# A change to a kernel

A Trainium2 kernel in raw Bass. Each change is traced through the code before it is run; then its result is given, and at the end why.

## The inputs

From the reference program:

~~~python
kernel_name = 'mk_gps_d1_gnn_r8_47cd07'
~~~

The reference program's inputs, by name, type and shape:

~~~text
x: float32 [6250, 256]
src: int32 [106250]
dst: int32 [106250]
edge_attr_256: float32 [106250, 256]
L0_gnn_weights: float32 [512, 256]
L0_gnn_h_bias: float32 [256]
L0_mix_w_qkv: float32 [256, 768]
L0_mix_b_qkv: float32 [768]
L0_mix_kln_g: float32 [32]
L0_mix_kln_b: float32 [32]
L0_mix_vln_g: float32 [32]
L0_mix_vln_b: float32 [32]
L0_mix_w1: float32 [256, 256]
L0_mix_b1: float32 [256]
L0_mix_w2: float32 [256, 256]
L0_mix_b2: float32 [256]
L0_ffn_Wr: float32 [256, 8]
L0_ffn_br: float32 [8]
L0_ffn_W1: float32 [8, 256, 512]
L0_ffn_b1: float32 [8, 512]
L0_ffn_W2: float32 [8, 512, 256]
L0_ffn_b2: float32 [8, 256]
L0_ffn_gamma: float32 [256]
L0_ffn_beta: float32 [256]
~~~

## The kernel

This version passes the check below. Parts that the changes do not touch are left out, as marked.

~~~python
from contextlib import ExitStack
import concourse.bass as bass
from concourse import mybir
ALU = mybir.AluOpType
ACT = mybir.ActivationFunctionType
AX = mybir.AxisListType.X
F32 = mybir.dt.float32
F32R = mybir.dt.float32r
F16 = mybir.dt.float16
I32 = mybir.dt.int32
U32 = mybir.dt.uint32
ds = bass.ds
P = 128
N = 6250
D = 256
E = 106250
KC = D // P
TN = 125
NT = N // TN
CN = 2 * TN
NC = NT // 2
CW = 256
GT = 10
HT = GT // 2
GE = P * GT
NG = -(-E // GE)
LAST = E - GE
W = 128
PASSES = -(-N // W)
NPAD = PASSES * W + W
HEADS = 8
HC = D // HEADS
GR = 2 * HEADS
EX = 8
F = 512
FC = 2 * F // P
EPS = 1e-5
CAPACITY = float(-(-N * 5 // (4 * EX)))
BLK = 10
GAP = 12000
MASKED = 1.0e6
def fin(it, back=0):
    return it + 3 - back
def wait_past(eng, semaphore, value):
    if not (isinstance(value, int) and value <= 0):
        eng.wait_ge(semaphore, value)
def gps_layer(nc, x, src_l, dst_l, edges, wgnn, hbias, w_qkv, wq_t, b_qkv, bq_l, kln_g, kln_b, vln_g, vln_b,
              w1, b1_l, w2, b2, wr, br, fw1, fb1_l, fw2, fb2, gamma, beta, out):
    ctx = ExitStack()
    with ctx:
        def alloc(stack):
            return lambda name, shape, dt=F32: stack.enter_context(nc.sbuf_tensor(name, shape, dt))
        def sem(name):
            return ctx.enter_context(nc.semaphore(name))
        table = nc.dram_tensor("xn_table", [N, 2 * D], F16, kind="Internal").ap()
        base_d = nc.dram_tensor("base_rows", [CN + N, D], F32, kind="Internal").ap()
        deg_d = nc.dram_tensor("deg_row", [1, N], F32, kind="Internal").ap()
# ... lines 58 to 82 left out
        src_sb = sbe("src_sb", [P, NG * GT], I32)
        idx = sbe("idx", [P, 2 * GT], I32)
        gmin = sbe("gmin", [P, NG])
        bcol = sbe("bcol", [NG, 1])
# ... lines 87 to 138 left out
        rst = sbn("rst", [TN, 2, 2])
# ... lines 140 to 184 left out
        bank = [ctx.enter_context(nc.psum_tensor(f"bank{b}", [P, 512], F32)) for b in range(8)]
# ... lines 186 to 188 left out
        zero_blk = acc_y[:, :, :].rearrange("p c n -> p (c n)").rearrange("p (b n) -> p b n", b=NT // BLK)
        dst_i = e32[:, :, :].rearrange("p k d -> p (k d)")[:, 0:NG * GT].bitcast(I32)
        rel_tmp = e32[:, :, :].rearrange("p k d -> p (k d)")[:, NG * GT:2 * NG * GT]
        rel_g = rel[:, :].rearrange("p (g k) -> p g k", k=GT)
        slots = [range(0, HT), range(HT, GT)]
        def wide(ap, n, m):
            return ap.unsqueeze(2).broadcast_to([ap.shape[0], n, m])
        s_dst, s_src, s_wkv, s_par, s_w2 = (sem(f"s_{n}") for n in ("dst", "src", "wkv", "par", "w2"))
        s_x = [sem(f"s_x{b}") for b in range(NT // BLK)]
        s_st, s_mv, s_ps, s_r1, s_xn, s_hi16, s_lo16, s_zero = (sem(f"s_{n}") for n in (
# ... lines 199 to 203 left out
        s_gat = [[sem(f"s_gat{u}{h}") for h in range(2)] for u in range(2)]
        s_idx, s_carry, s_fl, s_flx, s_tp, s_flt, s_pj, s_acc, s_dacc = (sem(f"s_{n}") for n in (
            "idx", "carry", "fl", "flx", "tp", "flt", "pj", "acc", "dacc"))
        s_hot, s_ehi, s_hot16, s_elo, s_edge, s_seg = ([sem(f"s_{n}{h}") for h in range(2)] for n in (
            "hot", "ehi", "hot16", "elo", "edge", "seg"))
# ... lines 209 to 216 left out
        s_pass, s_sums, s_pz, s_br, s_carry_v = (sem(f"s_{n}") for n in ("pass", "sums", "pz", "br", "carry_v"))
        s_dg, s_rw, s_hc, s_np, s_na, s_nd, s_y, s_fs, s_fv, s_sdn, s_rst, s_r2, s_mean = (
            sem(f"s_{n}") for n in ("dg", "rw", "hc", "np", "na", "nd", "y", "fs", "fv", "sdn", "rst", "r2", "mean"))
        s_bl, s_ft, s_fx = ([sem(f"s_{n}{u}") for u in range(2)] for n in ("bl", "ft", "fx"))
        s_rd, s_rp, s_ra, s_rm, s_top = (sem(f"s_{n}") for n in ("rd", "rp", "ra", "rm", "top"))
# ... lines 222 to 229 left out
        PAIRS_KV, PAIRS_MIX, PAIRS_REST = NT // 2, NC // 2, (NG - NT - 2 * (NC // 2) - 4) // 2
        G_MIX = NT + 2
        G_ODD = G_MIX + 2 * PAIRS_MIX
        G_REST = G_ODD + 2
        def schedule(eng, body, between, last=None):
            with eng.Fori(0, PAIRS_KV) as i:
                for u in range(2):
                    body(i * 2 + u, u, i, kv=i * 2 + u)
            between(0)
            for u in range(2):
                body(NT + u, u, NT // 2)
                between(1 + u)
            with eng.Fori(0, PAIRS_MIX) as i:
                for u in range(2):
                    body(i * 2 + (G_MIX + u), u, i + G_MIX // 2, mix=i * 2 + u)
            body(G_ODD, 0, G_ODD // 2, mix=NC - 1)
            body(G_ODD + 1, 1, G_ODD // 2, put=NC - 1)
            with eng.Fori(0, PAIRS_REST - 1) as i:
                for u in range(2):
                    body(i * 2 + (G_REST + u), u, i + G_REST // 2)
            for u in range(2):
                (last or body)(NG - 2 + u, u, NG // 2 - 1, ahead=u == 0)
        def general(eng, body, start=None, epilogue=None, last=None):
            eng.wait_ge(s_rel, 1)
            ok = eng.value_load(ok_i[0:1, 0:1], min_val=0, max_val=1)
            with eng.If(ok < 1):
                with eng.Fori(1, PASSES) as k:
                    if start is not None:
                        start(k)
                    with eng.Fori(0, NG // 2 - 1) as i:
                        for u in range(2):
                            body(k * NG + (i * 2 + u), u, k * (NG // 2) + i, g=i * 2 + u)
                    for u in range(2):
                        (last or body)(k * NG + (NG - 2 + u), u, k * (NG // 2) + (NG // 2 - 1), g=NG - 2 + u, ahead=u == 0)
                if epilogue is not None:
                    epilogue(NG * PASSES)
            if epilogue is not None:
                with eng.Else():
                    epilogue(NG)
        def chunks(eng, step):
            for c in range(2):
                step(c, c, 0)
            with eng.Fori(1, NC // 2 - 1) as i:
                for u in range(2):
                    step(i * 2 + u, u, i)
            for c in range(NC - 3, NC):
                step(c, c % 2, c // 2)
        @block.sync
        def _(sp):
            sp.dma_start(e32[:, :, :].rearrange("p k d -> p (k d)")[:, 0:NG * GT].bitcast(I32), dst_l).then_inc(s_dst, 16)
            for b in range(NT // BLK):
                rows = x[b * BLK * TN:(b + 1) * BLK * TN, :].rearrange("(t p) d -> p t d", p=TN)
                for a, z in ((0, 112), (112, TN)):
                    sp.dma_start(x_all[a:z, b * BLK:(b + 1) * BLK, :], rows[a:z]).then_inc(s_x[b], 16)
            sp.dma_start(src_sb[:, :], src_l).then_inc(s_src, 16)
            for c in range(KC):
                for j in range(2):
# ... lines 287 to 302 left out
            for b in range(NT // BLK):
                sp.wait_ge(s_lo16, b + 1)
                rows = table[b * BLK * TN:(b + 1) * BLK * TN, :].rearrange("(t p) d -> p t d", p=TN)
                o = (b % 2) * BLK
                for a, z in ((0, 112), (112, TN)):
                    sp.dma_start(rows[a:z], gring[a:z, o:o + BLK, :]).then_inc(s_tab[b % 2], 16)
            sp.wait_ge(s_wsplit, 2)
            sp.dma_start(w2_sb, w2.rearrange("(c p) d -> p c d", p=P)).then_inc(s_w2, 16)
            sp.wait_ge(s_rel, 1)
            def load_group(it, u, pair, start, kv, mix):
                rows = edges[ds(start, GE), :].rearrange("(p k) d -> p k d", k=GT)
                if kv is not None:
                    xr = x[ds(kv * TN, TN), :]
                if mix is not None:
                    xr = x[ds(mix * CN, CN), :].rearrange("(t p) d -> p t d", p=TN)
                for h in range(2):
                    part = rows[:, h * HT:(h + 1) * HT, :]
                    sp.wait_ge(s_elo[h], fin(it, 1))
                    sp.dma_start(e32[:, h * HT:(h + 1) * HT, :], part).then_inc(s_e[u][h], 16)
# ... lines 322 to 327 left out
            def body(it, u, pair, kv=None, mix=None, g=None, ahead=True, put=None):
                load_group(it, u, pair, (it if g is None else g) * GE, kv, mix)
            def last(it, u, pair, g=None, ahead=True):
                load_group(it, u, pair, (NG - 2) * GE if u == 0 else LAST, None, None)
            def between(step):
                if step == 2:
                    sp.wait_ge(s_xst, NT + 2)
            schedule(sp, body, between, last)
# ... lines 336 to 342 left out
            def fetch(c, u, i):
                rows = base_d[ds(c * CN + CN, CN), :].rearrange("(t p) d -> p t d", p=TN)
                wait_past(sp, s_bl[u], i * 32)
                for a, z in ((0, 112), (112, TN)):
                    sp.dma_start(x2[a:z, ds(c * 2, 2), :], rows[a:z]).then_inc(s_bl[u], 16)
            fetch(0, 0, 0)
            fetch(1, 1, 0)
            with sp.Fori(1, NC // 2) as i:
                for u in range(2):
                    fetch(i * 2 + u, u, i)
# ... lines 353 to 367 left out
            def store(c, u, i):
                rows = out[ds(c * CN, CN), :].rearrange("(t p) d -> p t d", p=TN)
                sp.wait_ge(s_res[u], i + 1)
                sp.dma_start(rows, res[:, u, :, :]).then_inc(s_out[u], 16)
            with sp.Fori(0, NC // 2) as i:
                for u in range(2):
                    store(i * 2 + u, u, i)
# ... lines 375 to 378 left out
        def _(pool):
# ... lines 380 to 398 left out
            def small(b):
                pool.wait_ge(s_mv, BLK * (b + 1))
                pool.tensor_scalar(ve[:, :], mvs[:, :, 1], EPS, None, ALU.add).then_inc(s_ps, 1)
                if b:
                    pool.wait_ge(s_r1, b)
                pool.tensor_scalar(nm[:, :], mvs[:, :, 0], -1.0, None, ALU.mult).then_inc(s_ps, 1)
                pool.wait_ge(s_ps, 3 * b + 2)
                pool.tensor_tensor(r1[:, ds(b * BLK, BLK)], ve[:, :], half[:, :], ALU.pow).then_inc(s_ps, 1)
                pool.wait_ge(s_ps, 3 * b + 3)
                pool.tensor_tensor(nmr1[:, ds(b * BLK, BLK)], nm[:, :], r1[:, ds(b * BLK, BLK)],
                                   ALU.mult).then_inc(s_r1, 1)
            def zero(b):
                pool.wait_ge(s_lo16, b + 1)
                pool.memset(zero_blk[:, ds(b, 1), :] if not isinstance(b, int) else zero_blk[:, b:b + 1, :],
                            0.0).then_inc(s_zero, 1)
            pool.wait_ge(s_const, 10)
# ... lines 415 to 421 left out
            def body(it, u, pair, kv=None, mix=None, g=None, ahead=True, put=None):
                pool.wait_ge(s_idx, fin(it))
                pool.sem_inc(s_carry, 1)
                for k in range(u * GT, (u + 1) * GT):
                    pool.indirect_dma_start(
                        out=gring[:, k, :], out_offset=None, in_=table,
                        in_offset=bass.IndirectOffsetOnAxis(ap=idx[:, k:k + 1], axis=0),
                    ).then_inc(s_gat[u][k % GT // HT], 16)
            with pool.Fori(0, NG // 2) as i:
                for u in range(2):
                    body(i * 2 + u, u, i)
            general(pool, body)
            pool.sem_inc(s_r2, 4)
            pool.wait_ge(s_sums, 1)
            def scales(c, u, i):
                pool.wait_ge(s_rst, c + 1)
                pool.tensor_copy(r2[:, ds(c * 2, 2)], rst[:, u, :]).then_inc(s_r2, 1)
                pool.tensor_tensor(nmr2[:, ds(c * 2, 2)], nmn[:, u, :], rst[:, u, :], ALU.mult).then_inc(s_r2, 1)
            scales(0, 0, 0)
            with pool.Fori(0, NC // 2) as i:
                for u in range(2):
                    scales(i * 2 + (1 + u), 1 - u, i)
            pool.wait_ge(s_top, 1)
            pool.memset(halfx[:, :], -0.5).then_inc(s_hc, 1)
            pool.wait_ge(s_hc, 1)
            pool.wait_ge(s_b2w, 1)
            pool.wait_ge(s_fb, 16 * 6)
            def residual(c, u, i):
                pool.wait_ge(s_xl2[u], i * 2 + 2)
                wait_past(pool, s_od[u], i)
                pool.tensor_tensor(xlb[:, u, :, :], xl[:, u, :, :], b2w[:, :].unsqueeze(1).broadcast_to([TN, 2, D]),
                                   ALU.add).then_inc(s_xlb[u], 1)
            def step(c, u, i):
                if not (isinstance(c, int) and c + 1 >= NC):
                    residual(c + 1, 1 - u, i + u)
                wait_past(pool, s_res[u], i)
                pool.tensor_tensor(xb[:, u, :, :], x2[:, ds(c * 2, 2), :], berow[:, :].unsqueeze(1).broadcast_to([TN, 2, D]),
                                   ALU.add).then_inc(s_xb[u], 1)
                pool.wait_ge(s_vx, c * 2 + 2)
                wait_past(pool, s_bnx, c)
                pool.tensor_tensor(rx[:, u, :], vex[:, u, :], halfx[:, :], ALU.pow).then_inc(s_rx, 1)
                pool.wait_ge(s_rx, c + 1)
                pool.tensor_tensor(bnx[:, u, :], nmx[:, u, :], rx[:, u, :], ALU.mult).then_inc(s_bnx, 1)
            residual(0, 0, 0)
            chunks(pool, step)
        @block.scalar
        def _(act):
            def copy(o, i):
                return nc.scalar.activation(o, i, ACT.Copy)
# ... lines 471 to 498 left out
            def flush(it, u):
                act.wait_ge(s_seg[1], fin(it, 1))
                act.wait_ge(s_tp, fin(it, 2))
                act.wait_ge(s_pj, fin(it, 2))
                copy(fl[:, :], ps_seg[1 - u][:, D:2 * D]).then_inc(s_fl, 1)
                copy(fl_t[:, 0:KC, :], ps_seg[1 - u][:, 0:D].rearrange("p (c n) -> p c n", c=KC)).then_inc(s_flx, 1)
            def flush_t(it):
                act.wait_ge(s_tp, fin(it, 1))
                copy(fl_t[:, KC:, :], ps_t[:, 0:D].rearrange("p (c n) -> p c n", c=KC)).then_inc(s_flt, 1)
            def epilogue(it):
                flush(it, 0)
                flush_t(it)
            def prepare(it, u, pair, h):
                act.wait_ge(s_e[u][h], 16 * (pair + 1))
                act.wait_ge(s_edge[h], fin(it, 1))
                copy(e_hi[:, h * HT:(h + 1) * HT, :], e32[:, h * HT:(h + 1) * HT, :]).then_inc(s_ehi[h], 1)
            def prepare16(it, h):
                act.wait_ge(s_hot[h], fin(it))
                act.wait_ge(s_seg[h], fin(it, 1))
                act.wait_ge(s_edge[1], fin(it, 1))
                copy(s16[:, h * HT:(h + 1) * HT, :], s32[:, h * HT:(h + 1) * HT, :].bitcast(F32)).then_inc(s_hot16[h], 1)
            def first_half(it, pair):
                prepare(it, 0, pair, 0)
                prepare16(it, 0)
            def body(it, u, pair, kv=None, mix=None, g=None, ahead=True, put=None):
# ... lines 524 to 569 left out
                if ahead:
                    prepare16(it + 1, 0)
            def between(step):
                if step == 2:
                    nc.scalar.activation(tab_in[:, 2:3], tab_in[:, 0:1], ACT.Gelu)
                    act.wait_ge(s_c, 3)
                    copy(m_hi[:, :, :], p_sb[:, :, :]).then_inc(s_ca, 1)
            first_half(0, 0)
            schedule(act, body, between)
            general(act, body, lambda k: first_half(k * NG, k * (NG // 2)), epilogue)
            act.wait_ge(s_sums, 1)
            act.wait_ge(s_nd, 2)
            nc.scalar.activation(degs[:, 1, :], degs[:, 0, :], ACT.Sqrt).then_inc(s_na, 1)
            def stage(c, u, i):
                act.wait_ge(s_ft[u], i + 1)
                copy(y_st[:, u, :, :], acc_y[:, :, ds(c * CN, CN)]).then_inc(s_y, 1)
            def deviation(c, u):
                act.wait_ge(s_fv, c * 2 + 1)
                nc.scalar.activation(sdn[:, u, :], ven[:, u, :], ACT.Sqrt).then_inc(s_sdn, 1)
            stage(0, 0, 0)
            with act.Fori(0, NC // 2) as i:
                for u in range(2):
                    stage(i * 2 + (1 + u), 1 - u, i + u)
                    deviation(i * 2 + u, u)
            deviation(NC - 1, 0)
            act.wait_ge(s_rd, 5)
            nc.scalar.activation(rt[0:1, 2, :], rt[0:1, 1, :], ACT.Exp, bias=rs[0:1, 1:2]).then_inc(s_ra, 1)
            act.wait_ge(s_rd, 16)
            nc.scalar.activation(rt[0:1, 9, :], rt[0:1, 8, :], ACT.Exp, bias=rs[0:1, 5:6]).then_inc(s_ra, 1)
            act.wait_ge(s_rd, 21)
            nc.scalar.activation(rt[0:1, 12, 0:2], rt[0:1, 11, 0:2], ACT.Exp, bias=rs[0:1, 8:9]).then_inc(s_ra, 1)
            for j in range(2):
                act.wait_ge(s_fw1[j], 16)
                copy(fw1_hi[:, :, j * F:(j + 1) * F], fw1_st[:, j, :, :]).then_inc(s_w1h, 1)
            for j in range(2):
                act.wait_ge(s_w2s, j + 1)
                copy(fw2_hi[:, j * (FC // 2):(j + 1) * (FC // 2), :], fw2_st[:, j, :, :]).then_inc(s_w2h, 1)
            act.wait_ge(s_fb, 16 * 6)
            def rows(c, u, i):
                wait_past(act, s_xlb[u], i)
                wait_past(act, s_xtp[u], i)
                for j in range(2):
                    nc.scalar.activation(xl[:, u, j, :], x2[:, ds(c * 2 + j, 1), :], ACT.Identity, bias=nmr2[:, ds(c * 2 + j, 1)],
                                         scale=r2[:, ds(c * 2 + j, 1)]).then_inc(s_xl2[u], 1)
            def rows_hi(c, u, i):
                act.wait_ge(s_xtp[u], i + 1)
                copy(xf_hi[:, :, 0:CN], ps_xt[:, 0:KC * CN].rearrange("p (c n) -> p c n", c=KC)).then_inc(s_xfh, 1)
            def hidden(c, u, i):
                for q in range(FC // 2):
                    act.wait_ge(s_g1, c * (FC // 2) + (q + 1))
                    if not (isinstance(c, int) and c == 0):
                        act.wait_ge(s_hl, c * (FC // 2) + (q + 1 - FC // 2))
                    for f in range(2 * q, 2 * q + 2):
                        nc.scalar.activation(h32[:, f, :], bank[q][:, (f % 2) * CW:(f % 2 + 1) * CW], ACT.Gelu,
                                             bias=fb1c[:, f:f + 1]).then_inc(s_ge, 1)
                    act.wait_ge(s_ge, c * FC + (2 * q + 2))
                    wait_past(act, s_g2[u], i)
                    copy(h_hi[:, u, 2 * q:2 * q + 2, :], h32[:, 2 * q:2 * q + 2, :]).then_inc(s_hh, 1)
            def normed(c, u, i):
                act.wait_ge(s_bnx, c + 1)
                wait_past(act, s_out[u], i * 16)
                for j in range(2):
                    nc.scalar.activation(res[:, u, j, :], o_sb[:, u, j, :], ACT.Identity, bias=bnx[:, u, j:j + 1],
                                         scale=rx[:, u, j:j + 1]).then_inc(s_rn[u], 1)
            def step(c, u, i):
                fixed = isinstance(c, int)
                if not (fixed and c + 2 >= NC):
                    rows(c + 2, u, i + 1)
                if not (fixed and c + 1 >= NC):
                    hidden(c + 1, 1 - u, i + u)
                if not (fixed and c + 2 >= NC):
                    rows_hi(c + 2, u, i + 1)
                if not (fixed and c == 0):
                    normed(c - 1, 1 - u, i + (u - 1))
            rows(0, 0, 0)
            rows_hi(0, 0, 0)
            rows(1, 1, 0)
            hidden(0, 0, 0)
            rows_hi(1, 1, 0)
            chunks(act, step)
            normed(NC - 1, (NC - 1) % 2, NC // 2)
        @block.tensor
        def _(pe):
# ... lines 653 to 674 left out
            def products(hi, lo):
                return ((hi[0], hi[1]), (hi[0], lo[1]), (lo[0], hi[1]))
            def transposes(it):
                pe.wait_ge(s_fl, fin(it, 1))
                pe.wait_ge(s_flt, fin(it, 2))
                for c in range(KC):
                    mm = pe.transpose(ps_t[:, c * W:(c + 1) * W], fl[:, c * P:(c + 1) * P], ident[:, :])
                mm.then_inc(s_tp, 1)
            def project(it):
                pe.wait_ge(s_flx, fin(it, 1))
                pe.wait_ge(s_flt, fin(it, 1))
                pe.wait_ge(s_acc, fin(it, 2))
                for o in range(KC):
                    for c in range(4):
                        mm = pe.matmul(ps_y[:, o * W:(o + 1) * W], lhsT=wg[:, c, o * P:(o + 1) * P], rhs=fl_t[:, c, :],
                                       start=c == 0, stop=c == 3)
                mm.then_inc(s_pj, 1)
            def epilogue(it):
                transposes(it)
                project(it)
            def edge_part(it, u, h):
                pe.wait_ge(s_hot[h], fin(it))
                pe.wait_ge(s_ehi[h], fin(it))
                if h == 1:
                    pe.wait_ge(s_hot16[0], fin(it))
                    pe.wait_ge(s_hot16[1], fin(it))
                    pe.wait_ge(s_dacc, fin(it, 1))
                    for k in range(GT):
                        pe.matmul(ps_deg[0:1, 0:W], lhsT=ones16[:, :], rhs=s16[:, k, :], start=k == 0, stop=k == GT - 1)
                if h == 0:
                    pe.wait_ge(s_flx, fin(it, 2))
# ... lines 706 to 708 left out
                for k in slots[h]:
                    mm = pe.matmul(ps_seg[u][:, D:2 * D], lhsT=s32[:, k, :], rhs=e_lo[:, k, :], start=False, stop=k == GT - 1, skip_group_check=True)
                mm.then_inc(s_edge[h], 1)
            def x_part(it, u, pair, h):
                pe.wait_ge(s_hot16[h], fin(it))
                pe.wait_ge(s_gat[u][h], (pair + 1) * (16 * HT))
                for k in slots[h]:
                    for j in range(2):
                        for c in range(KC):
                            mm = pe.matmul(ps_seg[u][:, c * W:(c + 1) * W], lhsT=gring[:, u * GT + k, j * D + c * P:j * D + (c + 1) * P],
                                           rhs=s16[:, k, :], start=False, stop=k == GT - 1 and j == 1, skip_group_check=True)
                mm.then_inc(s_seg[h], 1)
            def accumulate():
                for h in range(KC):
                    mm = pe.matmul(ps_acc[:, h * P:(h + 1) * P], lhsT=kvn[:, D + h * P:D + (h + 1) * P], rhs=kvn[:, h * P:(h + 1) * P],
                                   start=False, stop=True, skip_group_check=True)
                mm.then_inc(s_kva, 1)
            def body(it, u, pair, kv=None, mix=None, g=None, ahead=True, put=None):
# ... lines 727 to 772 left out
                x_part(it, u, pair, 1)
            def between(step):
                if step == 0:
                    pe.wait_ge(s_kvn, NT + 2)
                    accumulate()
                if step == 1:
                    pe.wait_ge(s_c, 1)
                    for h in range(KC):
                        mm = pe.matmul(ps_kv[:, h * D:(h + 1) * D], lhsT=kv_t[:, h, :], rhs=w1_sb[:, h, :], start=True, stop=True)
                    mm.then_inc(s_cp, 1)
                if step == 2:
                    pe.wait_ge(s_c, 2)
                    pe.wait_ge(s_xlo, NT + 2)
                    for o in range(KC):
                        for c in range(KC):
                            pe.matmul(ps_xt[:, o * D:(o + 1) * D], lhsT=wq_sb[:, c, o * P:(o + 1) * P], rhs=p_sb[:, c, :], start=c == 0, stop=c == KC - 1)
                    for f in range(KC):
                        for c in range(KC):
                            mm = pe.matmul(ps_acc[:, f:f + 1], lhsT=p_sb[:, c, f * P:(f + 1) * P], rhs=bq[:, c:c + 1], start=c == 0, stop=c == KC - 1)
                    mm.then_inc(s_cp, 1)
                    pe.wait_ge(s_c, 6)
                    pe.wait_ge(s_ca, 2)
            schedule(pe, body, between)
            general(pe, body, epilogue=epilogue)
            pe.wait_ge(s_sums, 1)
            pe.wait_ge(s_dg, 32)
            pe.transpose(ps_t[0:TN, 0:NT], deg_t[:, :], ident[0:NT, 0:NT]).then_inc(s_np, 1)
            pe.sem_inc(s_ft[0], 1)
            pe.sem_inc(s_ft[1], 1)
            ps_mean = ps_kv
            pe.wait_ge(s_nd, 1)
            for c in range(KC):
                pe.matmul(ps_mean[0:1, c * P:(c + 1) * P], lhsT=zcol[:, :], rhs=ones[:, :], start=c == 0, stop=True, skip_group_check=True)
            def rows(c, u, i):
                pe.wait_ge(s_y, c + 1)
                pe.wait_ge(s_fx[u], i * 2 + 2)
                for j in range(2):
                    for o in range(KC):
                        mm = pe.transpose(bank[u][0:TN, j * D + o * P:j * D + (o + 1) * P], y_st[:, u, o, j * TN:(j + 1) * TN], ident[:, :])
                mm.then_inc(s_ft[u], 1)
            def mean(c, u):
                pe.wait_ge(s_rst, c + 1)
                for j in range(2):
                    mm = pe.matmul(ps_mean[0:1, 0:D], lhsT=rst[:, u, j:j + 1], rhs=x2[:, ds(c * 2 + j, 1), :], start=False, stop=True, skip_group_check=True)
                mm.then_inc(s_mean, 1)
            rows(0, 0, 0)
            with pe.Fori(0, NC // 2) as i:
                for u in range(2):
                    rows(i * 2 + (1 + u), 1 - u, i + u)
                    mean(i * 2 + u, u)
            mean(NC - 1, 0)
            pe.wait_ge(s_rd, 1)
            pe.matmul(ps_t[0:1, 0:1], lhsT=nsum[:, :], rhs=ones[0:TN, 0:1], start=True, stop=True).then_inc(s_rp, 1)
            pe.wait_ge(s_rd, 2 + 1)
            for c in range(KC):
                mm = pe.matmul(ps_xt[:, c:c + 1], lhsT=mrow[0:1, c * P:(c + 1) * P], rhs=ones[0:1, 0:1], start=True, stop=True)
            mm.then_inc(s_rp, 1)
            pe.wait_ge(s_rm, 1)
            pe.wait_ge(s_rw, 32)
            for c in range(KC):
                mm = pe.matmul(ps_t[0:1, 0:EX], lhsT=mean_c[:, c:c + 1], rhs=wr_sb[:, c, :], start=c == 0, stop=c == KC - 1)
            mm.then_inc(s_rp, 1)
            pe.wait_ge(s_top, 2)
            pe.matmul(ps_y[:, 0:2], lhsT=ones[0:1, :], rhs=rt[0:1, 13, 0:2], start=True, stop=True).then_inc(s_bp, 1)
            pe.wait_ge(s_w2s, 4)
            for j in range(2):
# ... lines 839 to 841 left out
            def turn(c, u, i):
                pe.wait_ge(s_xl2[u], i * 2 + 2)
                wait_past(pe, s_xfl, c)
                for j in range(2):
                    for o in range(KC):
                        mm = pe.transpose(ps_xt[:, o * CN + j * TN:o * CN + (j + 1) * TN], xl[:, u, j, o * P:(o + 1) * P], ident[0:TN, 0:TN])
                mm.then_inc(s_xtp[u], 1)
            def first(c, u, i):
                pe.wait_ge(s_xfh, c + 1)
                pe.wait_ge(s_xfl, c + 1)
                for f in range(FC):
                    q = f // 2
                    if f % 2 == 0 and not (isinstance(c, int) and c == 0):
                        pe.wait_ge(s_ge, c * FC + (2 * q + 2 - FC))
                    ops = [(a[:, k, f * P:(f + 1) * P], b[:, k, :]) for k in range(KC) for a, b in products((fw1_hi, xf_hi), (fw1_lo, xf_lo))]
                    for n, (a, b) in enumerate(ops):
                        mm = pe.matmul(bank[q][:, (f % 2) * CW:(f % 2 + 1) * CW], lhsT=a, rhs=b, start=n == 0, stop=n == len(ops) - 1)
                    if f % 2:
                        mm.then_inc(s_g1, 1)
            def second(c, u, i):
                pe.wait_ge(s_hh, c * (FC // 2) + FC // 2)
                pe.wait_ge(s_hl, c * (FC // 2) + FC // 2)
                wait_past(pe, s_od[u], i)
                for j in range(2):
                    ops = [(a[:, u, f, j * TN:(j + 1) * TN], b[:, f, :]) for f in range(FC) for a, b in products((h_hi, fw2_hi), (h_lo, fw2_lo))]
                    for n, (a, b) in enumerate(ops):
                        mm = pe.matmul(ps_o[u][0:TN, j * D:(j + 1) * D], lhsT=a, rhs=b, start=n == 0, stop=n == len(ops) - 1)
                mm.then_inc(s_g2[u], 1)
            def step(c, u, i):
                fixed = isinstance(c, int)
                if not (fixed and c + 1 >= NC):
                    first(c + 1, 1 - u, i + u)
                if not (fixed and c + 2 >= NC):
                    turn(c + 2, u, i + 1)
                second(c, u, i)
# ... lines 877 to 881 left out
            pe.wait_ge(s_b2w, 1)
            chunks(pe, step)
        @block.vector
        def _(v):
            for s in (s_idx, s_hot[0], s_hot[1], s_elo[0], s_elo[1], s_xlo, s_xc, s_ve, s_kvn, s_hlo, s_b1, s_bs):
                v.sem_inc(s, 2)
            v.sem_inc(s_acc, 1)
# ... lines 889 to 891 left out
            v.memset(brow[:, :], 0).then_inc(s_br, 1)
            def stats(b):
                v.wait_ge(s_x[b], 32)
                if b:
                    v.wait_ge(s_mv, BLK * b)
                for j in range(BLK):
                    v.bn_stats(st6[:, j, :], x_all[:, b * BLK + j, :]).then_inc(s_st, 1)
                if b:
                    v.wait_ge(s_r1, b)
                for j in range(BLK):
                    v.wait_ge(s_st, b * BLK + j + 1)
                    v.bn_aggr(mvs[:, j, :], st6[:, j, :]).then_inc(s_mv, 1)
            def low(b):
                o = (b % 2) * BLK
                v.wait_ge(s_hi16, b + 1)
                v.tensor_tensor(gring[0:TN, o:o + BLK, D:2 * D], x_all[:, b * BLK:(b + 1) * BLK, :], gring[0:TN, o:o + BLK, 0:D],
                                ALU.subtract).then_inc(s_lo16, 1)
            v.wait_ge(s_dst, 16)
            v.tensor_copy(rel[:, :], dst_i).then_inc(s_d, 1)
            v.wait_ge(s_d, 1)
            v.tensor_reduce(gmin[:, :], rel_g, AX, ALU.min).then_inc(s_d, 1)
            v.wait_ge(s_dp, 1)
            v.tensor_reduce(bcol[:, :], ps_t[0:NG, 0:P], AX, ALU.min).then_inc(s_d, 1)
            v.wait_ge(s_d, 3)
            v.tensor_scalar(bcol_w[:, :], ones[0:NG, :], bcol[:, 0:1], None, ALU.mult).then_inc(s_d, 1)
            v.wait_ge(s_dp, 2)
            v.tensor_copy(bwide[:, :], ps_y[:, 0:NG]).then_inc(s_d, 1)
            stats(0)
            stats(1)
            v.wait_ge(s_d, 5)
            v.tensor_tensor(rel_g, rel_g, wide(bwide[:, :], NG, GT), ALU.subtract).then_inc(s_d, 1)
            v.wait_ge(s_d, 6)
            v.scalar_tensor_tensor(rel_tmp, rel[:, :], MASKED / 10, rel[:, :], ALU.is_lt, ALU.mult).then_inc(s_d, 1)
            v.wait_ge(s_d, 7)
            v.tensor_reduce(okc[:, 0:1], rel_tmp, AX, ALU.max).then_inc(s_d, 1)
            stats(2)
            low(0)
            v.wait_ge(s_dp, 3)
            v.tensor_reduce(okc[0:1, 1:2], ps_t[0:1, 0:P], AX, ALU.max).then_inc(s_d, 1)
            v.wait_ge(s_d, 9)
            v.tensor_scalar(okc[0:1, 2:3], okc[0:1, 1:2], float(W), None, ALU.is_lt).then_inc(s_d, 1)
            v.wait_ge(s_d, 10)
            v.tensor_copy(ok_i[:, :], okc[0:1, 2:3]).then_inc(s_d, 1)
            v.wait_ge(s_dp, 4)
            v.tensor_scalar(okc[:, 3:4], ps_xt[:, 0:1], -1.0, 1.0, ALU.mult, ALU.add).then_inc(s_d, 1)
            v.wait_ge(s_d, 12)
            v.tensor_scalar(gmin[:, :], bwide[:, :], okc[:, 3:4], None, ALU.mult).then_inc(s_d, 1)
            v.wait_ge(s_d, 13)
            v.tensor_tensor(rel_g, rel_g, wide(gmin[:, :], NG, GT), ALU.add).then_inc(s_d, 1)
            v.tensor_tensor(bwide[:, :], bwide[:, :], gmin[:, :], ALU.subtract).then_inc(s_d, 1)
            v.wait_ge(s_d, 15)
            v.wait_ge(s_br, 1)
            v.tensor_copy(brow[0:1, 1:NG + 1], bwide[0:1, :]).then_inc(s_rel, 1)
            for b in range(3, NT // BLK):
                low(b - 2)
                stats(b)
            low(NT // BLK - 2)
            low(NT // BLK - 1)
            v.wait_ge(s_iota, 1)
            v.tensor_copy(iota[:, :], iota_i[:, :]).then_inc(s_iota, 1)
            v.wait_ge(s_wkv, 16 * 6)
            wv = wstage[:, :, :].rearrange("p c (g e) -> p (c g) e", e=HC)
            v.tensor_reduce(wmean[:, :], wv, AX, ALU.add).then_inc(s_wprep, 1)
            v.wait_ge(s_wprep, 1)
            v.scalar_tensor_tensor(wv, wide(wmean[:, :], KC * GR, HC), -1.0 / HC, wv, ALU.mult, ALU.add).then_inc(s_wprep, 1)
            bv = bkv[:, :].rearrange("p (g e) -> p g e", e=HC)
            v.tensor_reduce(lnst[:, 0, :], bv, AX, ALU.add).then_inc(s_wprep, 1)
            v.wait_ge(s_wprep, 3)
            v.scalar_tensor_tensor(bv, wide(lnst[:, 0, :], GR, HC), -1.0 / HC, bv, ALU.mult, ALU.add).then_inc(s_wprep, 1)
            v.wait_ge(s_par, 16 * 11)
            v.tensor_tensor(brows[:, :], brows[:, :], hrows[:, :], ALU.add).then_inc(s_br, 1)
            v.wait_ge(s_wsplit, 1)
            v.tensor_tensor(wkv_lo[:, :, :], wstage[:, :, :], wkv_hi[:, :, :].bitcast(F32), ALU.subtract).then_inc(s_wsplit, 1)
            v.wait_ge(s_rel, 1)
            v.wait_ge(s_iota, 2)
            v.wait_ge(s_wprep, 4)
            v.wait_ge(s_br, 2)
            v.wait_ge(s_pz, 2)
            v.wait_ge(s_zero, 1 + NT // BLK)
            def take(g, u):
                v.tensor_copy(idx[:, u * GT:(u + 1) * GT], src_sb[:, ds(g * GT, GT)]).then_inc(s_idx, 1)
            def one_hot(it, g, h):
                a, z = h * HT, (h + 1) * HT
                v.wait_ge(s_edge[h], fin(it, 1))
                v.wait_ge(s_hot16[h], fin(it, 1))
                v.tensor_tensor(s32[:, a:z, :], iota[:, :].unsqueeze(1).broadcast_to([P, HT, W]),
                                rel[:, ds(g * GT + a, HT)].unsqueeze(2).broadcast_to([P, HT, W]), ALU.is_equal).then_inc(s_hot[h], 1)
            def low_edges(it, h):
                a, z = h * HT, (h + 1) * HT
                v.wait_ge(s_ehi[h], fin(it))
                v.tensor_tensor(e_lo[:, a:z, :], e32[:, a:z, :], e_hi[:, a:z, :].bitcast(F32), ALU.subtract).then_inc(s_elo[h], 1)
            def degrees(it, g):
                b = v.value_load(brow[0:1, ds(g, 1)], min_val=0, max_val=NPAD - W)
                v.wait_ge(s_seg[1], fin(it, 1))
                v.wait_ge(s_dacc, fin(it, 2))
                v.tensor_tensor(deg_row[0:1, ds(b, W)], deg_row[0:1, ds(b, W)], ps_deg[0:1, 0:W], ALU.add).then_inc(s_dacc, 1)
                return b
            def flush(it, b):
                v.wait_ge(s_pj, fin(it, 1))
                v.wait_ge(s_acc, fin(it, 2))
                v.tensor_tensor(acc_y[:, :, ds(b, W)], acc_y[:, :, ds(b, W)], ps_y[:, 0:KC * W].rearrange("p (c n) -> p c n", c=KC),
                                ALU.add).then_inc(s_acc, 1)
            def body(it, u, pair, kv=None, mix=None, g=None, ahead=True, put=None):
# ... lines 995 to 1002 left out
                if ahead:
                    take(g + 1, 1 - u)
                if kv is not None:
                    v.wait_ge(s_xhi, fin(kv))
# ... lines 1007 to 1040 left out
                if mix is not None:
                    v.wait_ge(s_b1, mix * 2 + 4)
                    v.wait_ge(s_mp, fin(mix))
                    v.tensor_tensor(xch[:, u, :, :], xch[:, u, :, :], ps_acc[0:TN, :].rearrange("p (t d) -> p t d", t=2), ALU.add).then_inc(s_bs, 1)
            def between(step):
                if step == 0:
                    v.wait_ge(s_kva, NT + 3)
                    v.wait_ge(s_mask, 1 + P // HC)
                    v.tensor_tensor(kv_t[:, :, :], ps_acc[:, 0:KC * P].rearrange("p (c n) -> p c n", c=KC),
                                    block_mask[:, :].unsqueeze(1).broadcast_to([P, KC, P]), ALU.mult).then_inc(s_c, 1)
                if step == 1:
                    v.wait_ge(s_cp, 1)
                    v.tensor_copy(p_sb[:, :, :], ps_kv[:, :].rearrange("p (c n) -> p c n", c=KC)).then_inc(s_c, 1)
                if step == 2:
                    v.wait_ge(s_cp, 2)
                    v.tensor_tensor(p_sb[:, :, :], ps_xt[:, :].rearrange("p (c n) -> p c n", c=KC), w1_sb[:, :, :], ALU.add).then_inc(s_c, 1)
                    v.tensor_tensor(bm[:, :], ps_acc[:, 0:KC], b1c[:, :], ALU.add).then_inc(s_c, 1)
                    v.tensor_tensor(w2_lo[:, :, :], w2_sb, w2_hi[:, :, :].bitcast(F32), ALU.subtract).then_inc(s_c, 1)
                    v.wait_ge(s_ca, 2)
                    v.wait_ge(s_c, 3)
                    v.tensor_tensor(m_lo[:, :, :], p_sb[:, :, :], m_hi[:, :, :].bitcast(F32), ALU.subtract).then_inc(s_c, 1)
            def start(k):
                for h in range(2):
                    v.wait_ge(s_hot[h], fin(k * NG, 1))
                v.wait_ge(s_seg[1], fin(k * NG, 2))
                v.tensor_scalar(rel[:, :], rel[:, :], -float(W), None, ALU.add).then_inc(s_pass, 1)
                v.tensor_copy(brow[0:1, 0:1], brow[0:1, NG:NG + 1]).then_inc(s_pass, 1)
                v.wait_ge(s_pass, k * 3 - 1)
                v.tensor_scalar(brow[0:1, 1:NG + 1], brow[0:1, 1:NG + 1], W, None, ALU.add).then_inc(s_pass, 1)
                v.wait_ge(s_pass, k * 3)
                v.sem_inc(s_carry_v, 1)
                first_half(k * NG)
            def first_half(it):
                take(0, 0)
                one_hot(it, 0, 0)
                low_edges(it, 0)
            def epilogue(it):
                flush(it, degrees(it, NG))
                v.wait_ge(s_dacc, fin(it, 1))
                v.wait_ge(s_acc, fin(it, 1))
                v.sem_inc(s_sums, 1)
            v.wait_ge(s_src, 16)
            first_half(0)
            schedule(v, body, between)
            general(v, body, start, epilogue)
            v.sem_inc(s_fx[0], 2)
            v.sem_inc(s_fx[1], 2)
            v.memset(zcol[:, :], 0.0).then_inc(s_nd, 1)
            v.wait_ge(s_np, 1)
            v.tensor_scalar(degs[:, 0, :], ps_t[0:TN, 0:NT], 1.0, None, ALU.max).then_inc(s_nd, 1)
            v.wait_ge(s_na, 1)
            v.reciprocal(degs[:, 2, :], degs[:, 1, :]).then_inc(s_nd, 1)
            v.wait_ge(s_nd, 3)
            v.scalar_tensor_tensor(norm[:, :], ps_t[0:TN, 0:NT], 0.0, degs[:, 2, :], ALU.is_gt, ALU.mult).then_inc(s_nd, 1)
            v.wait_ge(s_nd, 4)
            def rows(c, u, i):
                v.wait_ge(s_bl[u], i * 32 + 32)
                v.wait_ge(s_ft[u], i + 2)
                for j in range(2):
                    t = c * 2 + j
                    v.scalar_tensor_tensor(x2[:, ds(t, 1), :], bank[u][0:TN, j * D:(j + 1) * D].unsqueeze(1), norm[:, ds(t, 1)],
                                           x2[:, ds(t, 1), :], ALU.mult, ALU.add).then_inc(s_fx[u], 1)
                for j in range(2):
                    v.wait_ge(s_fx[u], i * 2 + (j + 3))
                    v.sem_inc(s_carry_v, 1)
                    v.bn_stats(st6n[:, j, :], x2[:, ds(c * 2 + j, 1), :]).then_inc(s_fs, 1)
                for j in range(2):
                    v.wait_ge(s_fs, c * 4 + (j + 1))
                    wait_past(v, s_fv, c * 2)
                    v.sem_inc(s_carry_v, 1)
                    v.bn_aggr(mvn[:, j, :], st6n[:, j, :]).then_inc(s_fs, 1)
                v.wait_ge(s_fs, c * 4 + 4)
                v.wait_ge(s_r2, c * 2 + 2)
                v.tensor_scalar(ven[:, u, :], mvn[:, :, 1], EPS, None, ALU.add).then_inc(s_fv, 1)
                v.tensor_scalar(nmn[:, u, :], mvn[:, :, 0], -1.0, None, ALU.mult).then_inc(s_fv, 1)
            def inverse(c, u):
                v.wait_ge(s_sdn, c + 1)
                v.reciprocal(rst[:, u, :], sdn[:, u, :]).then_inc(s_rst, 1)
            rows(0, 0, 0)
            with v.Fori(0, NC // 2) as i:
                for u in range(2):
                    rows(i * 2 + (1 + u), 1 - u, i + u)
                    inverse(i * 2 + u, u)
            inverse(NC - 1, 0)
            row = lambda n: rt[0:1, n, :]
            one = lambda n: rs[0:1, n:n + 1]
            v.wait_ge(s_r2, 2 * NC + 4)
            v.tensor_reduce(nsum[:, :], nmr2[:, :], AX, ALU.add).then_inc(s_rd, 1)
            v.wait_ge(s_rp, 1)
            v.tensor_copy(one(0), ps_t[0:1, 0:1]).then_inc(s_rd, 1)
            v.wait_ge(s_rd, 2)
            v.wait_ge(s_mean, NC)
            v.tensor_scalar(mrow[:, :], ps_kv[0:1, 0:D], one(0), 1.0 / N, ALU.add, ALU.mult).then_inc(s_rd, 1)
            v.wait_ge(s_rp, 2)
            v.tensor_copy(mean_c[:, :], ps_xt[:, 0:KC]).then_inc(s_rm, 1)
            v.wait_ge(s_rp, 3)
            v.wait_ge(s_rw, 32)
            v.tensor_tensor(row(1), ps_t[0:1, 0:EX], row(0), ALU.add).then_inc(s_rd, 1)
            v.wait_ge(s_rd, 4)
            v.tensor_reduce(one(1), row(1), AX, ALU.max, negate=True).then_inc(s_rd, 1)
            def softmax_rest(exps, total, inverse, result, n, m=EX):
                v.tensor_reduce(total, exps[:, 0:m], AX, ALU.add).then_inc(s_rd, 1)
                v.wait_ge(s_rd, n)
                v.reciprocal(inverse, total).then_inc(s_rd, 1)
                v.wait_ge(s_rd, n + 1)
                v.tensor_scalar(result[:, 0:m], exps[:, 0:m], inverse, None, ALU.mult).then_inc(s_rd, 1)
                v.wait_ge(s_rd, n + 2)
            v.wait_ge(s_ra, 1)
# ... lines 1149 to 1185 left out
            def rows_lo(c, u, i):
                v.wait_ge(s_xfh, c + 1)
                v.tensor_tensor(xf_lo[:, :, 0:CN], ps_xt[:, 0:KC * CN].rearrange("p (c n) -> p c n", c=KC), xf_hi[:, :, 0:CN].bitcast(F32),
                                ALU.subtract).then_inc(s_xfl, 1)
            def hidden(c, u, i):
                for q in range(FC // 2):
                    v.wait_ge(s_hh, c * (FC // 2) + (q + 1))
                    v.tensor_tensor(h_lo[:, u, 2 * q:2 * q + 2, :], h32[:, 2 * q:2 * q + 2, :], h_hi[:, u, 2 * q:2 * q + 2, :].bitcast(F32),
                                    ALU.subtract).then_inc(s_hl, 1)
# ... lines 1195 to 1212 left out
            def finish(c, u, i):
                v.wait_ge(s_rn[u], i * 2 + 2)
                v.tensor_tensor(res[:, u, :, :], res[:, u, :, :], grow[:, :].unsqueeze(1).broadcast_to([TN, 2, D]), ALU.mult).then_inc(s_rg[u], 1)
                v.wait_ge(s_rg[u], i + 1)
                v.wait_ge(s_xb[u], i + 1)
                v.tensor_tensor(res[:, u, :, :], res[:, u, :, :], xb[:, u, :, :], ALU.add).then_inc(s_res[u], 1)
            def step(c, u, i):
                fixed = isinstance(c, int)
                if not (fixed and c + 1 >= NC):
                    hidden(c + 1, 1 - u, i + u)
                if not (fixed and c + 2 >= NC):
                    rows_lo(c + 2, u, i + 1)
                if not (fixed and c == 0):
                    finish(c - 1, 1 - u, i + (u - 1))
                added(c, u, i)
# ... lines 1228 to 1239 left out
            rows_lo(1, 1, 0)
            chunks(v, step)
            finish(NC - 1, (NC - 1) % 2, NC // 2)
_ARGS = (("x", "x"), ("src_l", None), ("dst_l", None), ("edges", "edge_attr_256"), ("wgnn", "L0_gnn_weights"),
# ... lines 1244 to 1248 left out
def kernel(**inputs):
    import numpy as np
    import concourse.bacc as bacc
    from concourse.bass_utils import run_bass_kernel_spmd
    starts = [g * GE for g in range(NG - 1)] + [LAST]
    edge_of = np.array(starts)[None, :, None] + np.arange(P)[:, None, None] * GT + np.arange(GT)[None, None, :]
    dst = np.ascontiguousarray(np.asarray(inputs["dst"])[edge_of])
    repeated = edge_of[:, -1, :] < (NG - 1) * GE
    dst[:, -1, :][repeated] = int(MASKED)
    src = np.asarray(inputs["src"])[edge_of]
    w_qkv = np.asarray(inputs["L0_mix_w_qkv"])
# ... lines 1260 to 1266 left out
    for name, source in _ARGS:
        a = np.ascontiguousarray(laid[name] if source is None else np.asarray(inputs[source]))
        arrays[name] = a
        args.append(nc.dram_tensor(name, a.shape, mybir.dt.from_np(a.dtype), kind="ExternalInput").ap())
    out = nc.dram_tensor("out", (N, D), F32, kind="ExternalOutput").ap()
# ... lines 1272 to 1275 left out
~~~

## The check

Each version is built for the chip and then run in the instruction-level simulator with its race detector on. The run must end, and the outputs must be finite and agree with the reference within bounds. A version can fail by a data race, a semaphore race, a deadlock, NaN or inf, wrong values, a read of memory that it has not written, or a refusal by the build. The simulator fills memory that was never written with NaN and refuses most reads of bytes that still belong to an earlier tile. The race detector takes semaphore waits and drains, with what follows from them, as order. Queue order serves between TensorE's matmuls and transposes, except in the row-tile case below; on another engine it does not order a compute instruction's write after an earlier compute instruction's read, whatever the distance. It also counts as data races, when nothing orders them, two engines on one PSUM bank and 32-partition quadrant, reads included; two matmuls from different row tiles of one tiling mode into one bank and quadrant; and two Pool instructions in which different Q7 cores both read or both write the same 16 partitions, the cores being counted from each operand's start partition. A wait on an engine's compute instruction covers its earlier compute instructions. Most reads of SBUF or PSUM bytes last written under another tensor's name are refused, padding included.

## Change 1, to the kernel above

~~~diff
--- before.py
+++ after.py
@@ -266,6 +266,12 @@
             if epilogue is not None:
                 with eng.Else():
                     epilogue(NG)
+        def node_chunks(eng, step):
+            with eng.Fori(0, NC // 2 - 1) as i:
+                for u in range(2):
+                    step(i * 2 + u, u, i)
+            for c in range(NC - 3, NC):
+                step(c, c % 2, c // 2)
         def chunks(eng, step):
             for c in range(2):
                 step(c, c, 0)
@@ -437,10 +443,7 @@
                 pool.wait_ge(s_rst, c + 1)
                 pool.tensor_copy(r2[:, ds(c * 2, 2)], rst[:, u, :]).then_inc(s_r2, 1)
                 pool.tensor_tensor(nmr2[:, ds(c * 2, 2)], nmn[:, u, :], rst[:, u, :], ALU.mult).then_inc(s_r2, 1)
-            scales(0, 0, 0)
-            with pool.Fori(0, NC // 2) as i:
-                for u in range(2):
-                    scales(i * 2 + (1 + u), 1 - u, i)
+            node_chunks(pool, scales)
             pool.wait_ge(s_top, 1)
             pool.memset(halfx[:, :], -0.5).then_inc(s_hc, 1)
             pool.wait_ge(s_hc, 1)
@@ -586,12 +589,13 @@
             def deviation(c, u):
                 act.wait_ge(s_fv, c * 2 + 1)
                 nc.scalar.activation(sdn[:, u, :], ven[:, u, :], ACT.Sqrt).then_inc(s_sdn, 1)
+            def step(c, u, i):
+                if not (isinstance(c, int) and c + 2 >= NC):
+                    stage(c + 2, u, i + 1)
+                deviation(c, u)
             stage(0, 0, 0)
-            with act.Fori(0, NC // 2) as i:
-                for u in range(2):
-                    stage(i * 2 + (1 + u), 1 - u, i + u)
-                    deviation(i * 2 + u, u)
-            deviation(NC - 1, 0)
+            stage(1, 1, 0)
+            node_chunks(act, step)
             act.wait_ge(s_rd, 5)
             nc.scalar.activation(rt[0:1, 2, :], rt[0:1, 1, :], ACT.Exp, bias=rs[0:1, 1:2]).then_inc(s_ra, 1)
             act.wait_ge(s_rd, 16)
@@ -815,12 +819,13 @@
                 for j in range(2):
                     mm = pe.matmul(ps_mean[0:1, 0:D], lhsT=rst[:, u, j:j + 1], rhs=x2[:, ds(c * 2 + j, 1), :], start=False, stop=True, skip_group_check=True)
                 mm.then_inc(s_mean, 1)
+            def step(c, u, i):
+                if not (isinstance(c, int) and c + 2 >= NC):
+                    rows(c + 2, u, i + 1)
+                mean(c, u)
             rows(0, 0, 0)
-            with pe.Fori(0, NC // 2) as i:
-                for u in range(2):
-                    rows(i * 2 + (1 + u), 1 - u, i + u)
-                    mean(i * 2 + u, u)
-            mean(NC - 1, 0)
+            rows(1, 1, 0)
+            node_chunks(pe, step)
             pe.wait_ge(s_rd, 1)
             pe.matmul(ps_t[0:1, 0:1], lhsT=nsum[:, :], rhs=ones[0:TN, 0:1], start=True, stop=True).then_inc(s_rp, 1)
             pe.wait_ge(s_rd, 2 + 1)
@@ -916,6 +921,8 @@
             v.tensor_scalar(bcol_w[:, :], ones[0:NG, :], bcol[:, 0:1], None, ALU.mult).then_inc(s_d, 1)
             v.wait_ge(s_dp, 2)
             v.tensor_copy(bwide[:, :], ps_y[:, 0:NG]).then_inc(s_d, 1)
+            def take(g, u):
+                v.tensor_copy(idx[:, u * GT:(u + 1) * GT], src_sb[:, ds(g * GT, GT)]).then_inc(s_idx, 1)
             stats(0)
             stats(1)
             v.wait_ge(s_d, 5)
@@ -926,6 +933,7 @@
             v.tensor_reduce(okc[:, 0:1], rel_tmp, AX, ALU.max).then_inc(s_d, 1)
             stats(2)
             low(0)
+            stats(3)
             v.wait_ge(s_dp, 3)
             v.tensor_reduce(okc[0:1, 1:2], ps_t[0:1, 0:P], AX, ALU.max).then_inc(s_d, 1)
             v.wait_ge(s_d, 9)
@@ -942,11 +950,13 @@
             v.wait_ge(s_d, 15)
             v.wait_ge(s_br, 1)
             v.tensor_copy(brow[0:1, 1:NG + 1], bwide[0:1, :]).then_inc(s_rel, 1)
-            for b in range(3, NT // BLK):
-                low(b - 2)
-                stats(b)
-            low(NT // BLK - 2)
-            low(NT // BLK - 1)
+            low(1)
+            stats(4)
+            low(2)
+            v.wait_ge(s_src, 16)
+            take(0, 0)
+            low(3)
+            low(4)
             v.wait_ge(s_iota, 1)
             v.tensor_copy(iota[:, :], iota_i[:, :]).then_inc(s_iota, 1)
             v.wait_ge(s_wkv, 16 * 6)
@@ -968,8 +978,6 @@
             v.wait_ge(s_br, 2)
             v.wait_ge(s_pz, 2)
             v.wait_ge(s_zero, 1 + NT // BLK)
-            def take(g, u):
-                v.tensor_copy(idx[:, u * GT:(u + 1) * GT], src_sb[:, ds(g * GT, GT)]).then_inc(s_idx, 1)
             def one_hot(it, g, h):
                 a, z = h * HT, (h + 1) * HT
                 v.wait_ge(s_edge[h], fin(it, 1))
@@ -1069,9 +1077,9 @@
                 v.tensor_scalar(brow[0:1, 1:NG + 1], brow[0:1, 1:NG + 1], W, None, ALU.add).then_inc(s_pass, 1)
                 v.wait_ge(s_pass, k * 3)
                 v.sem_inc(s_carry_v, 1)
+                take(0, 0)
                 first_half(k * NG)
             def first_half(it):
-                take(0, 0)
                 one_hot(it, 0, 0)
                 low_edges(it, 0)
             def epilogue(it):
@@ -1079,7 +1087,6 @@
                 v.wait_ge(s_dacc, fin(it, 1))
                 v.wait_ge(s_acc, fin(it, 1))
                 v.sem_inc(s_sums, 1)
-            v.wait_ge(s_src, 16)
             first_half(0)
             schedule(v, body, between)
             general(v, body, start, epilogue)
@@ -1116,12 +1123,12 @@
             def inverse(c, u):
                 v.wait_ge(s_sdn, c + 1)
                 v.reciprocal(rst[:, u, :], sdn[:, u, :]).then_inc(s_rst, 1)
+            def step(c, u, i):
+                if not (isinstance(c, int) and c + 1 >= NC):
+                    rows(c + 1, 1 - u, i + u)
+                inverse(c, u)
             rows(0, 0, 0)
-            with v.Fori(0, NC // 2) as i:
-                for u in range(2):
-                    rows(i * 2 + (1 + u), 1 - u, i + u)
-                    inverse(i * 2 + u, u)
-            inverse(NC - 1, 0)
+            node_chunks(v, step)
             row = lambda n: rt[0:1, n, :]
             one = lambda n: rs[0:1, n:n + 1]
             v.wait_ge(s_r2, 2 * NC + 4)
~~~

### Trace

**Step 1. The diff, hunk by hunk.**
- `node_chunks` is new: a loop over `Fori(0, NC // 2 - 1)` with two chunks per trip, then `range(NC - 3, NC)`.
- Pool: `scales` runs through `node_chunks`; `r2`, `nmr2`, `rst`, `nmn`, `s_rst`, `s_r2`.
- Scalar: `stage(0)`, `stage(1)`, then `stage(c+2)` before `deviation(c)`; `y_st`, `sdn`, `s_ft`, `s_y`, `s_sdn`.
- Tensor: `rows(0)`, `rows(1)`, then `rows(c+2)` before `mean(c)`; `bank[0..1]`, `ps_mean`, `rst`, `x2`, `s_ft`, `s_mean`.
- Vector, start: `take` is defined earlier; `stats(3)`, `stats(4)` and the `low` calls are reordered; `take(0, 0)` and the `s_src` wait move up; `idx`, `s_idx`.
- Vector, `start(k)`/`first_half`: `take(0, 0)` moves from `first_half` into `start`.
- Vector, node phase: `rows(c+1)` then `inverse(c)` through `node_chunks`.

**Step 2. Ranges.** N = 6250 and TN = 125 give NT = 50, NC = 25, `NC // 2` = 12. The `Fori` covers i = 0..10, hence c = 0..21; the tail is c = 22, 23, 24 with u = 0, 1, 0 and i = 11, 11, 12. Every chunk runs once, with u = c % 2 and i = c // 2. In the old `scales(i*2 + (1+u), 1-u, i)` the slot was also c % 2, and `i` is unused there. Ranges and slots agree.

**Step 3. Does `take(0, 0)` still count correctly?** `s_idx` starts at 2 through `v.sem_inc(s, 2)`, and the early take makes it 3, which is `fin(0)`. The new `v.wait_ge(s_src, 16)` stands directly before the take, so `src_sb` is loaded. In `start(k)` the explicit take precedes `first_half(k * NG)`, the same place as before. The gather could now see `s_idx` earlier, so its protection against an unfinished `table` must come from Pool waits in lines 415 to 421, which are left out and not judged.

**Step 4. Can `stats(3)` before `low(1)` block?** It waits `s_x[3]` at 32, `s_mv` at 30 and `s_r1` at 3. `stats(2)` supplies `s_mv` = 30, and `small(2)` needs just that plus its own Pool results. `low(0)` has already run. Where Pool places its `zero` calls among the `small` calls is in left-out lines, so nothing printed shows a cycle.

**Step 5. `y_st` and `bank[u]` with two chunks ahead.** `s_ft[0]` and `s_ft[1]` begin at 1. `stage(2)` waits `s_ft[0] >= 2`, met by `rows(0)` on TensorE, the earlier reader of `y_st[:, 0]`. `rows(2)` waits `s_fx[0] >= 4`: 2 initial plus two from Vector `rows(0)`, the reader of `bank[0]`. Mid-run, `stage(12)` waits `s_ft[0] >= 7`, which is `rows(10)`. At the end `rows(24)` waits `s_fx[0] >= 26`, met after Vector `rows(22)`. Slots are released by their readers.

**Step 6. Does the deeper lookahead deadlock?** TensorE `rows(c+2)` needs Vector `rows(c)`, which needs `s_r2 >= 2c + 2`. With 4 granted initially, that means `scales` through c-2, hence `inverse(c-2)` and `deviation(c-2)`. On Scalar, `deviation(c-2)` follows `stage(c)`, which needs only TensorE `rows(c-2)`. None of these waits on a `mean`. No cycle.

**Step 7. `ven`, `nmn`, `sdn`.** Vector `rows(c)` rewrites `ven[:, u]` and `nmn[:, u]` after `s_r2 >= 2c + 2`, so `scales(c-2)` has finished, and behind it `inverse(c-2)` and `deviation(c-2)`. `deviation(c)` rewrites `sdn[:, u]` after `s_fv >= 2c + 1`, posted by Vector after `inverse(c-2)`. These close.

**Step 8. `rst` has two slots: who holds `inverse(c)` back until `mean(c-2)` has read?** Two readers exist, Pool `scales(c-2)` and TensorE `mean(c-2)` through `lhsT=rst[:, u, j:j + 1]`. Pool is covered by step 7. For TensorE no wait names `s_mean` before `v.wait_ge(s_mean, NC)`, so the order must come indirectly from `s_ft`.

The new TensorE order is rows0, rows1, rows2, mean0, rows3, mean1, rows4, mean2, and so on, so `mean(c-2)` stands just before `rows(c+1)`. Vector executes `rows(c+1)` before `inverse(c)`, and that `rows` waits for TensorE `rows(c+1)` by `v.wait_ge(s_ft[u], i + 2)`.
- First reuse, c = 2: Vector `rows(3)` waits `s_ft[1] >= 3`, TensorE `rows(3)`, which follows `mean(0)`. Ordered.
- Middle, c = 12: `rows(13)` on TensorE follows `mean(10)`. Ordered.
- c = 23: Vector `rows(24)` waits `s_ft[0] >= 14`, TensorE `rows(24)`, which follows `mean(21)`. Ordered.

The PSUM page of the Trainium skill states that matmuls start and complete in program order, which supports reading the `s_ft` increment as covering earlier means.

**Step 9. The last trip, c = 24.** `if not (isinstance(c, int) and c + 1 >= NC)` skips `rows(25)`, so the latest `s_ft` wait before `inverse(24)` is still the one on TensorE `rows(24)`. The TensorE tail is: `step(22)` = rows24, mean22; `step(23)` = mean23; `step(24)` = mean24. `mean(22)` therefore lies after `rows(24)` and is not covered. It reads `rst[:, 0, :]`, and `inverse(24)` writes `rst[:, 0, :]`.

Is there another path? `inverse(24)` waits `s_sdn >= 25`, posted by `deviation(24)`, which waits `s_fv >= 49` from Vector `rows(24)`. That in turn waits `s_bl[0]`, `s_ft[0] >= 14` and `s_r2 >= 50`, the last from Pool `scales(22)`, which waits only `s_rst`. Scalar's last TensorE-related wait is `stage(24)` on `s_ft[0] >= 13`, earlier still. After `rows(24)`, TensorE posts only `s_mean` in this phase, and its one waiter comes after `inverse(24)`. No path exists.

The old order was rows23, mean22, rows24, mean23, mean24, where the wait on `rows(24)` did cover `mean(22)`. The extra lookahead removed it. The architecture page of the Trainium skill says engines run in parallel unless a semaphore stands between them, so this is an unordered read and write of SBUF.

**Step 10. Remaining reads.** `mean(c)` reads `x2` rows written by Vector `rows(c)` and ordered by `s_rst >= c + 1`; those rows are not rewritten in this phase. `ps_mean` is read by Vector only after `s_mean` reaches 25. Both close.

**Step 11. Weighing.** One fault follows from printed lines: the final `inverse(24)` may overwrite slot 0 of `rst` while `mean(22)` reads it. It lacks order on every schedule, even if timing normally leaves the values right, and the race detector judges order. Left-out Pool lines might hold an earlier fault, but nothing printed points there. The forecast is a data race on `rst`.

Verdict before the run: it fails with a data race (chance of passing: 5 in 100).

### Result

The version failed with a data race.

~~~text
RaceCondition: Single-core race (core 0)
WRITE(rst) without proper synchronization with prior op READ(rst) which is PE instruction #8095, but this WRITE is only synchronized with PE instructions through #8094.
Prior Instruction I-4310 :  PE Matmult wait:S[s_rst]>=23 out=[dt.float32@bank6_set:[[512, 1], [1, 256]]] in=[dt.float32@x2_set+11264:[[12800, 125], [1, 256]], dt.float32@rst_set:[[4, 125], [1, 1]]] start_tensor_calc=False stop_tensor_calc=True tile_size=(128, 32) tile_position=(0, 0) 
Current Instruction I-6599 : DVE Reciprocal wait:S[s_sdn]>=25 out=[dt.float32@rst_set:[[4, 125], [1, 2]]] in=[dt.float32@sdn_set:[[4, 125], [1, 2]]]  update:S[s_rst]++1
~~~

## Trying a fix

Step 9 found this fault. PE #8095, I-4310 with `s_rst` >= 23, is the first matmul of `mean(22)`; #8094 ends `rows(24)`. I-6599, with `s_sdn` >= 25, is `inverse(24)`. The repair must order that write after `mean(22)`, the 23rd `s_mean` increment.

~~~diff
--- before.py
+++ after.py
@@ -1127,4 +1127,6 @@
                 if not (isinstance(c, int) and c + 1 >= NC):
                     rows(c + 1, 1 - u, i + u)
+                else:
+                    v.wait_ge(s_mean, c - 1)
                 inverse(c, u)
             rows(0, 0, 0)
~~~

The `else` is taken only for c = 24 and waits `s_mean` >= 23, which `mean(22)` posts after both reads of `rst`. That mean needs only `inverse(22)`, already issued, so no cycle arises. The later increments come from TensorE after the counted one, so the count is safe. Earlier chunks keep their `s_ft` order. The remaining risk is a later fault, hidden by this stop, in buffers whose release rests on left-out lines; the printed waits show none. Chance of passing: 90 in 100.

The patched version passed the check.

The patched version passed in the simulator, but was not run on a chip. It cures the fault: one wait, at c = 24, holds the overwrite of slot 0 until its reader is done. All lookahead stays; only the unsafe overlap goes. TensorE's tail could instead issue `mean(22)` before `rows(24)`. "That mean needs only `inverse(22)`" is false: it also queues behind TensorE `rows(24)`, which Vector `rows(24)` has already awaited.

## Why change 1 failed

The check takes semaphore waits, and what follows from them, as order between engines; Vector's write after a TensorE read needs such a path. Before the change, TensorE issued `mean(22)` ahead of `rows(24)`, so Vector's existing `s_ft` wait covered it. The architecture page agrees: engines run in parallel unless a semaphore orders them. A chip could thus read an overwritten `rst`; whether timing lets that happen is not run.

The trace in hindsight. The forecast was right, and step 9 decided it.

Step 6 is false in "None of these waits on a `mean`": on TensorE's in-order queue `rows(c+2)` stands behind `mean(c-1)`, which waits `s_rst >= c`. Its conclusion stands: `inverse(c-1)` comes after Vector `rows(c)`, whose TensorE partner `rows(c)` was issued earlier, and its `deviation(c-1)` needs no later TensorE work. The counts 14, 49, 50 and 25 recount correctly.

Steps 3 and 4 left Pool's left-out waits open. The patched version passes without touching those moves, which settles the doubts for the simulator only.

To carry over. When one engine's lookahead deepens, list each reader of a double-buffered tile that was released only through a later instruction of that engine, and check the last chunk, where the lookahead stops issuing that instruction.
